# A change to a kernel

A Trainium2 kernel in raw Bass. Each change is traced through the code before it is run; then its result is given, and at the end why.

## The inputs

The reference program's inputs, by name, type and shape:

~~~text
x: float32 [16, 128, 256]
ctx_1024: float32 [16, 128, 256]
mask_1x1xSxS2_if1: int32 [1, 1, 128, 128]
mask_BxSxS2_fk0: float32 [16, 128, 128]
g_xattn: float32 [2]
g_ffn: float32 [2]
L0_xattn_Wq: float32 [256, 256]
L0_xattn_bq: float32 [256]
L0_xattn_Wk: float32 [256, 256]
L0_xattn_bk: float32 [256]
L0_xattn_Wv: float32 [256, 256]
L0_xattn_bv: float32 [256]
L0_xattn_Wo: float32 [256, 256]
L0_xattn_bo: float32 [256]
L0_ffn_Wg: float32 [8, 256, 256]
L0_ffn_Wu: float32 [8, 256, 256]
L0_ffn_Wd: float32 [8, 256, 256]
L0_ffn_Wr: float32 [256, 8]
L0_ffn_temperature: float32 [1]
L1_xattn_Wq: float32 [256, 256]
L1_xattn_bq: float32 [256]
L1_xattn_Wk: float32 [256, 256]
L1_xattn_bk: float32 [256]
L1_xattn_Wv: float32 [256, 256]
L1_xattn_bv: float32 [256]
L1_ffn_wg: float32 [256, 8]
L1_ffn_w1: float32 [8, 256, 1024]
L1_ffn_w2: float32 [8, 1024, 256]
~~~

## The kernel

This version passes the check below. Parts that the changes do not touch are left out, as marked.

~~~python
import math
from contextlib import ExitStack
import numpy as np
import concourse.bass as bass
from concourse import mybir
ALU = mybir.AluOpType
ACT = mybir.ActivationFunctionType
AX = mybir.AxisListType
F32 = mybir.dt.float32
F32R = mybir.dt.float32r
BF16 = mybir.dt.bfloat16
I32 = mybir.dt.int32
P = 128
B, S, D = 16, 128, 256
K2 = D // P
H, DH = 16, 16
T = B * S
GB = 4
G = B // GB
GT = GB * S
UNITS = 2 * B
E = 8
# ... lines 23 to 26 left out
NH = B // 2
PARTS = 4
# ... lines 29 to 31 left out
ROW = D + 4
# ... lines 33 to 40 left out
C_ID, C_TRI, C_ODD, C_IDX, C_REV, C_TOK, C_OWN, C_END = 0, 128, 256, 257, 257 + 128, 257 + 256, 257 + 272, 257 + 288
# ... lines 42 to 56 left out
        self.sem, self.per = sem, per
# ... lines 58 to 68 left out
        self.last = 0
# ... lines 70 to 73 left out
def block_kernel(nc, x, ctxT, maskf, mask0, gx, gf, wa0, bcols, bv0, bo0, w0, wrs, temp, wa1, bv1,
                 w1, w2, const, out, slots, kept):
    with ExitStack() as ctx:
        def sem(name):
            return ctx.enter_context(nc.semaphore(name))
        def sb(name, cols, dt=F32):
            return ctx.enter_context(nc.sbuf_tensor(name, [P, cols], dt))
        psum = ctx.enter_context(nc.psum_tensor("psum", [P, 8, 512], F32))
        ps = psum
        MX, ST, TL, GA, UP, DN = 0, 2, 4, 5, 6, 7
        x_all = sb("x_all", B * ROW).rearrange("p (t c) -> p t c", c=ROW)
        cst = sb("cst", C_N)
        ident = cst[:, C_ID:C_ID + P]
        neg_ident = sb("neg_ident", P)
        parity = sb("parity", 2)
        ones_r = sb("ones_r", P, F32R)
# ... lines 90 to 98 left out
        wr_raw = sb("wr_raw", 2 * K2 * E).rearrange("p (l k n) -> p l k n", l=2, k=K2)
# ... lines 100 to 122 left out
        wr = [w.rearrange("p (l k n) -> p l k n", l=2, k=K2) for w in pair(2 * K2 * P)]
# ... lines 124 to 142 left out
        def fcut(cols):
            wat[0] += cols
            assert wat[0] <= WORK, wat
            return work[:, wat[0] - cols:wat[0]]
# ... lines 147 to 185 left out
        p1T = fcut(GT).rearrange("p (b q) -> p b q", b=GB)
        lg1T = fcut(GT)
# ... lines 188 to 194 stand in the diff
        xn_a = [fcut(D) for _ in range(GB)]
        stB = fcut(6 * GB).rearrange("p (n s) -> p n s", s=6)
# ... lines 197 to 202 left out
        raw4 = [fcut(4096).rearrange("p (a n) -> p a n", a=2) for _ in range(2)]
        xd = [fcut(D) for _ in range(2)]
# ... lines 205 to 209 left out
        def reciprocal_root(dve, step, var, r, t):
            step(dve.tensor_scalar(t, var, EPS, None, ALU.add))
            step(dve.tensor_scalar(r.bitcast(I32), t.bitcast(I32), -0.5, float(0x5f3759df), ALU.mult, ALU.add))
            for _ in range(3):
                step(dve.tensor_tensor(u := scratch[:, 0:r.shape[1]], r, r, ALU.mult))
                step(dve.scalar_tensor_tensor(u, u, -0.5, t, ALU.mult, ALU.mult))
                step(dve.scalar_tensor_tensor(r, u, 1.5, r, ALU.add, ALU.mult))
        def alone(eng):
            eng.sem_inc(s_passed, 1)
        s_mask0 = sem("mask0_loaded")
        s_const, s_small, s_bias = sem("const_loaded"), sem("small_loaded"), sem("column_biases_loaded")
# ... lines 221 to 223 left out
        s_setup = Steps(sem("vector_setup_step"), 0)
        s_wa_hi, s_wa_lo = sem("attn_weights_high"), sem("attn_weights_low")
# ... lines 226 to 231 stand in the diff
        k_hi, k_lo, k_m = sem("k_high"), sem("k_low"), sem("k_masked")
        v_ok = sem("v_ready")
# ... lines 234 to 253 left out
        def signal(name, per):
            sg[name] = Signal(sem(name), per)
# ... lines 256 to 268 stand in the diff
        s1, s1m, m1 = sem("scores1_ready"), sem("scores1_masked"), sem("max1_ready")
        e1 = sem("probs1_ready")
        t1, p1_ok = sem("probs1_transposed"), sem("probs1T_ready")
        a1 = sem("attn1_ready")
        x3 = sem("x3_ready")
        l1, l1c, l1t = sem("logits1_ready"), sem("logits1_copied"), sem("logits1_transposed")
        ex1, r1e = sem("gate_shift_ready"), sem("gate_exp_ready")
        oh1, loc1, dest = sem("onehot_ready"), sem("places_ready"), sem("rows_ready")
        s_xs = [sem(f"{n}_slots_loaded") for n in ("first", "second", "other")]
        s_raw4 = [sem(f"expert1_weights_loaded{i}") for i in range(2)]
        w4_hi, w4_l1, w4_l2 = signal("expert1_high", 4), signal("expert1_w1_low", 2), signal("expert1_w2_low", 2)
# ... lines 280 to 305 left out
        def routed_at(b):
            return b // GB - 1 if b % GB == 0 and 0 < b // GB <= G else None
        def norm_at(b):
            if routed_at(b) is not None:
                h = b // 2 + 2
            elif b % 2 and routed_at(b - 1) is None:
# ... lines 312 to 315 left out
        def runs(n):
            return 0 <= n < NF
# ... lines 318 to 324 stand in the diff
                sp.dma_start(c_half[h % 2], ctxT[:, h * HT:(h + 1) * HT].rearrange("(k p) t -> p k t", p=P)
                             ).then_inc(s_c[h % 2], 16)
            def weights(m):
                sp.dma_start(wa0_raw[:, m, :, :], wa0[m].rearrange("(k p) n -> p k n", p=P)).then_inc(s_waraw[m], 16)
            def x_load(i, a, z):
                sp.dma_start(x_all[:, a:z, 0:D], x[a:z].rearrange("b s d -> s b d")).then_inc(s_x[i], 16)
# ... lines 331 to 344 left out
            for i, b in enumerate((bv0, bo0, bv1)):
                sp.dma_start(biasr[:, i * D:(i + 1) * D], b.rearrange("(a d) -> a d", a=1).to_broadcast([P, D])
                             ).then_inc(s_small, 16)
            sp.dma_start(wr_raw, wrs.rearrange("l (k p) e -> p l k e", p=P)).then_inc(s_small, 16)
            for a, i, n in ((gx, 0, 2), (gf, 2, 2), (temp, 4, 1)):
                sp.dma_start(scal[:, i:i + n], a.rearrange("(a d) -> a d", a=1).to_broadcast([P, n])
                             ).then_inc(s_small, 16)
# ... lines 352 to 386 left out
            def base_out(g):
                sp.wait_ge(x3, GB * g + GB)
# ... lines 389 to 451 left out
        def _(act):
# ... lines 453 to 524 left out
            def normalise_a(g):
                act.wait_ge(sa, g + 1)
                if g:
                    act.wait_ge(nat, GB * g)
                else:
                    act.wait_ge(x1t, B)
                for t in range(g * GB, (g + 1) * GB):
                    act.activation(xn_a[t % GB], x_all[:, t, 0:D], ACT.Identity, bias=shiftA[:, t:t + 1], scale=rstdA[:, t:t + 1]
                                   ).then_inc(na, 1)
            def ctx3_high(g):
                act.wait_ge(s_c3, g * 16 + 16)
                if g:
                    act.wait_ge(pk3, 2 * g)
                    act.wait_ge(pv3, 2 * g)
                act.activation(cT[0], c_in, ACT.Copy).then_inc(c3_hi, 1)
# ... lines 540 to 576 left out
            def logits_copy(g):
# ... lines 578 to 580 left out
                act.activation(lgT[0:E, :], ps[0:E, MX, :], ACT.Copy).then_inc(lgc, 1)
            for b in range(GB, STEPS):
                fa, fb = experts_of(b)
                nxt = (b + 1) // 2 + 1
                ahead, group, chosen = nxt < NH, routed_at(b), routed_at(b - 1)
# ... lines 586 to 630 left out
                if group is not None:
                    sigmoid_exp(group)
            w4_hi.credit(act)
            def split(g, i, a):
                act.wait_ge(s_raw4[i], 32 * g + 32)
                if not isinstance(g, int) or (g, i) != (0, 0):
                    act.wait_ge(d4.sem, d4.before(g, i + 1))
                act.activation(w4[i][0][:, a, :], raw4[i][:, a, :], ACT.Copy).then_inc(w4_hi.sem, 1)
            def xa_high(g):
                for c in range(2):
                    act.wait_ge(nat, GB * g + 2 * c + 2)
# ... lines 642 to 654 stand in the diff
                    if g:
                        act.wait_ge(a1, 2 * g)
                    act.activation(v1[:, 2 * c:2 * c + 2, :], ps[:, 2 + c, :].rearrange("p (b n) -> p b n", b=2), ACT.Copy
                                   ).then_inc(v1_ok, 1)
            def k1_evict(g):
                for m in range(2):
                    act.wait_ge(pk3, 2 * g + m + 1)
                    if g:
                        act.wait_ge(s1, g)
                    act.activation(k1[:, m, :], ps[:, m, :], ACT.Identity, bias=biasc[:, 6 + m:7 + m]).then_inc(k1_ok, 1)
            def q1_evict(g):
                for m in range(2):
                    act.wait_ge(pq3, 2 * g + m + 1)
                    act.activation(q1[:, m, :], ps[:, m, :], ACT.Identity, bias=bq1s[:, m:m + 1], scale=1.0 / 16
                                   ).then_inc(q1_ok, 1)
            def exponentials1(g):
                act.wait_ge(m1, g + 1)
                if g:
                    act.wait_ge(x3, GB * g)
                for b in range(GB):
                    act.activation(sc1[:, b, :], sc1[:, b, :], ACT.Exp, bias=nmax[:, b:b + 1], accum_out=sum1[:, b:b + 1]
                                   ).then_inc(e1, 1)
            def probs_copy(g):
                act.wait_ge(t1, g + 1)
                if g:
                    act.wait_ge(a1, 2 * g)
                act.activation(p1T, ps[:, 4, :].rearrange("p (b q) -> p b q", b=GB), ACT.Copy).then_inc(p1_ok, 1)
            def xb_high(g):
                for c in range(2):
                    act.wait_ge(nbt, GB * g + 2 * c + 2)
                    if g:
                        act.wait_ge(l1, g)
                    act.activation(two_seqs(xnT_b[0], c), in_bank(mix_banks(g) + c), ACT.Copy).then_inc(nb_hi, 1)
            def logits1_copy(g):
                act.wait_ge(l1, g + 1)
                if g:
                    act.wait_ge(l1t, g)
                act.activation(lg1T[0:E, :], ps[0:E, gate_bank(g), :], ACT.Copy).then_inc(l1c, 1)
            def gate_exp(g):
                act.wait_ge(ex1, g + 1)
                act.activation(r3[3], r3[2], ACT.Exp).then_inc(r1e, 1)
# ... lines 696 to 713 left out
            exponentials1(0)
            silu(28, 0)
            xa_high(1)
            h_high(28, 0)
            probs_copy(0)
            silu(28, 1)
            ctx3_high(1)
            h_high(28, 1)
            silu(29, 0)
            h_high(29, 0)
# ... lines 724 to 730 stand in the diff
            silu(30, 1)
            logits1_copy(0)
            h_high(30, 1)
            k1_evict(1)
            silu(31, 0)
            gate_exp(0)
            h_high(31, 0)
            q1_evict(1)
            silu(31, 1)
            normalise_a(2)
# ... lines 741 to 775 stand in the diff
                act.wait_ge(xd_t.sem, xd_t.now(g, i + 1))
                act.wait_ge(h1.sem, h1.before(g, 8 * i + 8))
# ... lines 778 to 790 left out
            def turn(g, last):
                for i in range(2):
                    nxt = (g, 1) if i == 0 else (g + 1, 0)
                    more = i == 0 or not last
# ... lines 795 to 809 left out
        def _(dve):
            su = s_setup
            def step(ins):
                dve.wait_ge(vs.sem, vs.done(ins))
            def weights_low(n):
                m = ORDER0[n]
                dve.wait_ge(s_wa_hi, n + 1)
                dve.tensor_tensor(wa[1][:, m, :, :], wa0_raw[:, m, :, :], wa[0][:, m, :, :], ALU.subtract).then_inc(s_wa_lo, 1)
# ... lines 818 to 840 left out
            def small_ready():
# ... lines 842 to 845 left out
                dve.wait_ge(su.sem, su.last)
# ... lines 847 to 849 left out
            def moments0(h):
# ... lines 851 to 853 left out
                dve.wait_ge(vs.sem, vs.last)
# ... lines 855 to 908 left out
            def o_low(b):
                dve.wait_ge(oT_hi, b + 1)
                dve.tensor_tensor(oT[1], front(TL), oT[0], ALU.subtract).then_inc(oT_lo, 1)
# ... lines 912 to 914 left out
            def add_residual(b):
# ... lines 916 to 918 left out
                dve.scalar_tensor_tensor(xo, ps[:, TL, 256:512], tgate[:, 0:1], xo, ALU.mult, ALU.add).then_inc(x1, 1)
# ... lines 920 to 934 left out
            def x1_low(b):
                dve.wait_ge(x1_hi, b + 1)
                sel = slice(b % GB * P, (b % GB + 1) * P)
                dve.tensor_tensor(xnF[b // GB % 2][1][:, :, sel], front(x1_bank(b)), xnF[b // GB % 2][0][:, :, sel],
                                  ALU.subtract).then_inc(x1_lo, 1)
# ... lines 940 to 944 left out
            def h_low(n, m):
                i = 2 * n + m
                dve.wait_ge(hh, i + 1)
                dve.tensor_tensor(hT[n % 2][1][:, m, :], gu[i % 2], hT[n % 2][0][:, m, :], ALU.subtract).then_inc(hl, 1)
            def accumulate(n, half):
# ... lines 950 to 955 left out
                for j in range(2):
                    t = 2 * half + j
                    ins = dve.scalar_tensor_tensor(x_all[:, g * GB + t, 0:D], ps[:, DN, j * D:(j + 1) * D],
# ... lines 959 to 965 left out
            def over_e(col):
                return col.rearrange("p (t o) -> p t o", o=1).to_broadcast([P, GB, E])
# ... lines 968 to 975 left out
            def routing_z(g):
                dve.wait_ge(lgt, g + 1)
# ... lines 978 to 983 stand in the diff
                seq(dve.scalar_tensor_tensor(rt[6], rt[1], 0.0, rt[6], ALU.is_le, ALU.mult))
                dve.wait_ge(r_inh, g + 1)
                seq(dve.tensor_scalar(rt[2], rt[2], 1.0, None, ALU.add))
                seq(dve.reciprocal(rt[2], rt[2]))
                seq(dve.tensor_scalar(rt[2], rt[2], -GOLD, None, ALU.add))
                dve.scalar_tensor_tensor(rt[3], rt[2], -1.0, rt[2], ALU.mult, ALU.max).then_inc(r_dist, 1)
            def zones(g):
                dve.wait_ge(r_in, g + 1)
                seq(dve.tensor_tensor(rt[4], rt[4], rt[6], ALU.mult))
                seq(dve.tensor_reduce(rs[0], r[4], AX.X, ALU.add))
# ... lines 994 to 1010 left out
            def stats_a(g, col):
                dve.wait_ge(ac, 2 * E * (g + 1))
                for b in range(GB):
                    vs.done(dve.bn_stats(stA[:, col + b, :], x_all[:, g * GB + b, 0:D]))
            def moments_a(g, col):
                dve.wait_ge(vs.sem, vs.last)
                for b in range(GB):
                    vs.done(dve.bn_aggr(mvA[:, g * GB + b, :], stA[:, col + b, :]))
                dve.wait_ge(vs.sem, vs.last)
            def root_a(first, groups):
                sel = slice(first * GB, (first + groups) * GB)
                reciprocal_root(dve, step, mvA[:, sel, 1:2].rearrange("p n o -> p (n o)"), rstdA[:, sel],
                                newtonA[:, 0:groups * GB])
                dve.scalar_tensor_tensor(shiftA[:, sel], mvA[:, sel, 0:1].rearrange("p n o -> p (n o)"), -1.0, rstdA[:, sel],
                                         ALU.mult, ALU.mult).then_inc(sa, groups)
# ... lines 1026 to 1036 left out
            dve.wait_ge(su.sem, su.last)
# ... lines 1038 to 1042 left out
            dve.wait_ge(s_small, 16 * 7)
# ... lines 1044 to 1073 left out
            for b in range(GB, STEPS):
                fa, fb = experts_of(b)
                nxt = (b + 1) // 2 + 1
                ahead, group, chosen = nxt < NH, routed_at(b), routed_at(b - 1)
# ... lines 1078 to 1140 left out
                    else:
                        q_low(nxt, TL)
                if runs(fb):
# ... lines 1144 to 1149 stand in the diff
                    else:
                        v_add(nxt, TL)
                if runs(fb):
                    h_low(fb, 1)
                if group is not None:
                    distance(group)
                if runs(fb - 1):
                    accumulate(fb - 1, 1)
            def xa_low(g):
                for c in range(2):
                    dve.wait_ge(na_hi, 2 * g + c + 1)
                    dve.tensor_tensor(two_seqs(xnT[1], c), in_bank(2 + c), two_seqs(xnT[0], c), ALU.subtract
                                      ).then_inc(na_lo, 1)
            def mask_and_max(g):
# ... lines 1164 to 1174 left out
            def attention_gates(g):
                dve.wait_ge(e1, GB * g + GB)
                step(dve.reciprocal(gsc, sum1))
                step(dve.tensor_scalar(gsc, gsc, tgate[:, 1:2], None, ALU.mult))
            def add_attention(g):
                for b in range(GB):
                    dve.wait_ge(a1, 2 * g + b // 2 + 1)
                    dve.wait_ge(xv, g * GB + b + 1)
                    xo = x_all[:, g * GB + b, 0:D]
                    dve.scalar_tensor_tensor(xo, ps[:, mix_banks(g) + b // 2, (b % 2) * D:(b % 2 + 1) * D], gsc[:, b:b + 1],
                                             xo, ALU.mult, ALU.add).then_inc(x3, 1)
            def moments_b(g):
                dve.wait_ge(x3, GB * g + GB)
                for b in range(GB):
                    vs.done(dve.bn_stats(stB[:, b, :], x_all[:, g * GB + b, 0:D]))
                dve.wait_ge(vs.sem, vs.last)
                for b in range(GB):
                    vs.done(dve.bn_aggr(mvB[:, b, :], stB[:, b, :]))
                dve.wait_ge(vs.sem, vs.last)
            def root_b(g):
                sel = slice(g * GB, (g + 1) * GB)
                r = x_all[:, sel, D:D + 1].rearrange("p n o -> p (n o)")
                reciprocal_root(dve, step, mvB[:, :, 1:2].rearrange("p n o -> p (n o)"), r, newtonB)
                dve.scalar_tensor_tensor(x_all[:, sel, D + 1:D + 2], mvB[:, :, 0:1], -1.0, x_all[:, sel, D:D + 1],
                                         ALU.mult, ALU.mult).then_inc(sb_ok, 1)
            def xb_low(g):
                for c in range(2):
                    dve.wait_ge(nb_hi, 2 * g + c + 1)
                    dve.tensor_tensor(two_seqs(xnT_b[1], c), in_bank(mix_banks(g) + c), two_seqs(xnT_b[0], c), ALU.subtract
                                      ).then_inc(nb_lo, 1)
            top, rank, gate, row, place = (r3s[i] for i in range(5))
            def over8(col):
                return col.rearrange("p (t o) -> p t o", o=1).to_broadcast([P, GB, E])
            def pick_expert(g):
                lp = ps[:, gate_bank(g), 0:GB * E].rearrange("p (b e) -> p b e", e=E)
                dve.wait_ge(l1t, g + 1)
                step(dve.tensor_reduce(top, lp, AX.X, ALU.max))
                step(dve.tensor_tensor(r3[0], lp, over8(top), ALU.is_equal))
                step(dve.tensor_tensor(r3[0], r3[0], cst[:, C_REV:C_REV + GB * E].rearrange("p (b e) -> p b e", e=E), ALU.mult))
# ... lines 1214 to 1222 stand in the diff
                dve.wait_ge(r1e, g + 1)
                step(dve.tensor_reduce(gate, r3[3], AX.X, ALU.add))
                step(dve.reciprocal(gate, gate))
                step(dve.tensor_scalar(x_all[:, g * GB:(g + 1) * GB, D + 2:D + 3], gate.rearrange("p (b o) -> p b o", o=1),
                                       tgate[:, 3:4], None, ALU.mult))
            def pick_place(g):
                dve.wait_ge(loc1, g + 1)
                step(dve.tensor_tensor(r3[1], ps[:, gate_bank(g), GB * E:2 * GB * E].rearrange("p (b e) -> p b e", e=E),
                                       oh_b[:, :, :], ALU.mult))
                step(dve.tensor_reduce(place, r3[1], AX.X, ALU.add))
                step(dve.tensor_tensor(row, row, place, ALU.add))
                step(dve.scalar_tensor_tensor(row, place, float(CAP), row, ALU.is_lt, ALU.mult))
                dve.tensor_tensor(tok_idx[:, g * GB:(g + 1) * GB], row, cst[:, C_OWN + g * GB:C_OWN + (g + 1) * GB], ALU.add
                                  ).then_inc(dest, 1)
# ... lines 1237 to 1293 left out
            slot_and_gate(0)
            h_mult(31, 1)
            pick_place(0)
# ... lines 1297 to 1299 left out
            accumulate(31, 1)
            mask_and_max(1)
# ... lines 1302 to 1335 stand in the diff
                                      ).then_inc(xd_ok.sem, 1)
            def slots_low(g, i):
                dve.wait_ge(di_hi.sem, di_hi.now(g, i + 1))
                dve.tensor_tensor(slot_cols(diT[i][1]), in_bank(6 + i), slot_cols(diT[i][0]), ALU.subtract
                                  ).then_inc(di_lo.sem, 1)
            def split_w2(g, i):
                dve.wait_ge(w4_hi.sem, w4_hi.now(g, 2 * i + 2))
                dve.tensor_tensor(w4[i][1][:, 1, :], raw4[i][:, 1, :], w4[i][0][:, 1, :], ALU.subtract).then_inc(w4_l2.sem, 1)
            def hidden_low(g, i, f):
                dve.wait_ge(h1_hi.sem, h1_hi.now(g, 8 * i + f + 1))
                dve.scalar_tensor_tensor(h4[i][1][:, f, :], ps[:, f % 4, 0:CAP], 0.0, h4[i][0][:, f, :], ALU.max, ALU.subtract
                                         ).then_inc(h1_lo.sem, 1)
            def rows_out(g, i, last):
# ... lines 1349 to 1356 left out
                for j in range(2):
# ... lines 1358 to 1360 left out
                    ins = dve.scalar_tensor_tensor(yo[i][j], ps[:, 4 if last and j else 4 + i, j * D:(j + 1) * D], row[:, D + 2:D + 3],
                                                   row[:, 0:D], ALU.mult, ALU.add)
                    ins.then_inc(y4.sem if j else ds4.sem, 1)
            def turn(g, last):
                for i in range(2):
                    nxt = (g, 1) if i == 0 else (g + 1, 0)
                    more = i == 0 or not last
                    for f in range(8):
                        hidden_low(g, i, f)
                    if more:
                        slots_low(*nxt)
                        split_w2(*nxt)
                    rows_out(g, i, last and i == 1)
# ... lines 1374 to 1379 stand in the diff
        @block.tensor
        def _(pe):
            THREE = ((0, 0), (0, 1), (1, 0))
            def product(dst, left, right, last_of=None):
                n = 0
                for k in range(K2):
                    for i, j in THREE:
                        mm = pe.matmul(dst, left(i, k), right(j, k), start=(n == 0), stop=(n == 3 * K2 - 1))
                        n += 1
                return mm
# ... lines 1390 to 1395 left out
            def v_project(h, bank):
                pe.wait_ge(c_lo, h + 1)
                for s in range(2):
                    mm = product(ps[:, bank, s * D:(s + 1) * D], lambda i, k: cH[h % 2][i][:, k, s * P:(s + 1) * P],
                                 lambda j, k: wa[j][:, 2, k, :])
                mm.then_inc(pj_v, 1)
            def xn_transpose(h, bank):
                pe.wait_ge(ln0, 2 * h + 2)
                for s in range(2):
                    for k in range(K2):
                        mm = pe.transpose(ps[:, bank, s * 256 + k * P:s * 256 + (k + 1) * P], xn0[s][:, k * P:(k + 1) * P], ident)
                mm.then_inc(xt_tr, 1)
# ... lines 1408 to 1412 left out
            def hide_for_max(u):
                if u:
# ... lines 1415 to 1420 stand in the diff
            def hide_shifted(u):
                if u:
                    pe.wait_ge(ex, u)
                for j in range(2):
                    pe.matmul(ps[:, ST + j, :], ident_b[:, :], hide[:, 1:2, :].to_broadcast([P, 4, P]), start=True, stop=False,
                              skip_group_check=True)
            def scores_for_max(u):
# ... lines 1428 to 1432 left out
                for m in range(2):
                    for j in range(2):
                        r = 32 * (2 * gp + j)
                        mm = pe.matmul(ps[:, MX + j, m * 256:(m + 1) * 256], qT[h % 2][r:r + 32, m, t:t + P],
                                       kM[h % 2][r:r + 32, m, :, t:t + P], start=False, stop=True, skip_group_check=True)
                mm.then_inc(sc_q, 1)
# ... lines 1439 to 1451 left out
            def shift(u):
                pe.wait_ge(dg, u + 1)
                for j in range(2):
                    mm = pe.matmul(ps[:, ST + j, :], ones_r[:, :], diag[:, 4 * j:4 * j + 4, :],
                                   start=False, stop=True, skip_group_check=True)
                mm.then_inc(sc_k, 1)
# ... lines 1458 to 1465 left out
            def values(b):
# ... lines 1467 to 1477 left out
                for gp in range(2):
                    for j in range(2):
                        c = 2 * gp + j
                        for s in range(4):
                            head = (s // 2) * 8 + c * 2 + s % 2
                            mm = pe.matmul(ps[32 * s:32 * s + 32, TL, c * P:(c + 1) * P], v0[h % 2][:, b % 2, head, :],
                                           probs[gp][:, 4 * j + s, :], start=True, stop=True, skip_group_check=True)
                mm.then_inc(pv, 1)
            def o_transpose(b):
                pe.wait_ge(o_raw, b + 1)
                for c in range(4):
                    mm = pe.transpose(ps[:, TL, c * P:(c + 1) * P], oT_raw[:, c, :], ident)
                mm.then_inc(o_tr, 1)
            def o_back(b):
                pe.wait_ge(o_n, b + 1)
                for k in range(K2):
                    mm = pe.transpose(ps[:, TL, k * P:(k + 1) * P], o_tok[:, k * P:(k + 1) * P], ident)
                mm.then_inc(o_nt, 1)
# ... lines 1496 to 1498 left out
            def x1_transpose(b):
# ... lines 1500 to 1502 left out
                for k in range(K2):
                    mm = pe.transpose(ps[:, x1_bank(b), k * P:(k + 1) * P], xn1[:, k * P:(k + 1) * P], ident)
                mm.then_inc(x1t, 1)
# ... lines 1506 to 1522 left out
            def down(n, half):
# ... lines 1524 to 1531 left out
                for j in range(2):
                    t = 2 * half + j
                    mm = product(ps[:, DN, j * D:(j + 1) * D], lambda a, k: hT[n % 2][a][:, k, t * P:(t + 1) * P],
                                 lambda c, k: w2s[n % 2][c][:, GU + k * D:GU + (k + 1) * D])
                mm.then_inc(dn, 1)
# ... lines 1537 to 1544 stand in the diff
            pe.wait_ge(s_wa_lo, 1)
            k_project(0, GA)
            pe.wait_ge(s_const, 16)
# ... lines 1548 to 1593 left out
            for b in range(GB, STEPS):
# ... lines 1595 to 1622 left out
                group = routed_at(b)
# ... lines 1624 to 1659 left out
            def transposes3(g, xn3, bank, ready, done):
                for b in range(GB):
                    pe.wait_ge(ready, GB * g + b + 1)
                    for k in range(K2):
                        mm = pe.transpose(ps[:, bank + b // 2, (b % 2) * 256 + k * P:(b % 2) * 256 + (k + 1) * P],
                                          xn3[b][:, k * P:(k + 1) * P], ident)
                    mm.then_inc(done, 1)
            def k1_project(g):
                pe.wait_ge(c3_hi, g + 1)
                pe.wait_ge(c3_lo, g + 1)
                if g == 0:
                    pe.wait_ge(r_z, G)
# ... lines 1672 to 1680 left out
            def xa_transpose(g):
                if g:
                    pe.wait_ge(v1_ok, 2 * g)
                transposes3(g, xn_a, 2, na, nat)
            def v1_project(g):
                pe.wait_ge(c3_hi, g + 1)
                pe.wait_ge(c3_lo, g + 1)
                pe.wait_ge(na_hi, 2 * g + 2)
                pe.wait_ge(na_lo, 2 * g + 2)
                for c in range(2):
                    for i in range(2):
                        b = 2 * c + i
                        mm = product(ps[:, 2 + c, i * D:(i + 1) * D], lambda i, k: cT[i][:, k, b * P:(b + 1) * P],
                                     lambda j, k: wa[j][:, 2, k, :])
                    mm.then_inc(pv3, 1)
            def q1_project(g):
                pe.wait_ge(na_hi, 2 * g + 2)
                pe.wait_ge(na_lo, 2 * g + 2)
                pe.wait_ge(k1_ok, 2 * g + 2)
                for m in range(2):
                    product(ps[:, m, :], lambda i, k: wa[i][:, 0, k, m * P:(m + 1) * P], lambda j, k: xnT[j][:, k, :]
                            ).then_inc(pq3, 1)
            def scores1(g):
                pe.wait_ge(q1_ok, 2 * g + 2)
                if g == 1:
                    pe.wait_ge(dest, 1)
                elif g:
                    pe.wait_ge(p1_ok, g)
                for b in range(GB):
                    for k in range(2):
                        mm = pe.matmul(ps[:, 4, b * P:(b + 1) * P], q1[:, k, b * P:(b + 1) * P], k1[:, k, b * P:(b + 1) * P],
                                       start=(k == 0), stop=(k == 1))
                mm.then_inc(s1, 1)
            def probs_transpose(g):
                for b in range(GB):
                    pe.wait_ge(e1, GB * g + b + 1)
                    mm = pe.transpose(ps[:, 4, b * P:(b + 1) * P], sc1[:, b, :], ident)
                mm.then_inc(t1, 1)
            def attend(g):
# ... lines 1720 to 1724 left out
                for b in range(GB):
                    mm = pe.matmul(ps[:, mix_banks(g) + b // 2, (b % 2) * D:(b % 2 + 1) * D], p1T[:, b, :], v1[:, b, :],
                                   start=True, stop=True)
# ... lines 1728 to 1739 stand in the diff
                for b in range(GB):
                    mm = pe.transpose(ps[:, gate_bank(g), b * E:(b + 1) * E], lg1T[0:E, b * P:(b + 1) * P], ident[0:E, 0:E])
                mm.then_inc(l1t, 1)
            def places(g):
                pe.wait_ge(oh1, g + 1)
                place = ps[:, gate_bank(g), GB * E:2 * GB * E].rearrange("p (b e) -> p b e", e=E)
                pe.matmul(place, tri_b[:, :], oh_b[:, :, :], start=True, stop=False)
                for b in range(GB - 1):
                    pe.matmul(place[:, b + 1:GB, :], ones_b[:, :], oh_b[:, b:b + 1, :].to_broadcast([P, GB - 1 - b, E]),
                              start=False, stop=False, skip_group_check=True)
                pe.matmul(place, ones_b[:, :], ones_before[:, :].rearrange("p (o e) -> p o e", o=1).to_broadcast([P, GB, E]),
                          start=False, stop=True).then_inc(loc1, 1)
# ... lines 1752 to 1791 left out
            q1_project(1)
            gate_up(31, 1)
            down(30, 1)
            scores1(1)
# ... lines 1796 to 1799 left out
            pe.wait_ge(ac, 2 * NF)
            def keep_warm(n):
# ... lines 1802 to 1839 stand in the diff
                pe.wait_ge(xd_ok.sem, xd_ok.now(g, 2 * i + 2))
                pe.wait_ge(di_lo.sem, di_lo.before(g, i + 1))
                for j in range(2):
                    for k in range(K2):
                        mm = pe.transpose(ps[:, 6 + i, j * 256 + k * P:j * 256 + (k + 1) * P], xd[j][:, k * P:(k + 1) * P], ident)
                mm.then_inc(xd_t.sem, 1)
            def hidden(g, i, f):
                n = 8 * i + f
                if f == 0:
# ... lines 1849 to 1851 left out
                    pe.wait_ge(w4_l1.sem, w4_l1.now(g, i + 1))
# ... lines 1853 to 1855 left out
            def down4(g, i, last):
                pe.wait_ge(w4_hi.sem, w4_hi.now(g, 2 * i + 2))
                pe.wait_ge(w4_l2.sem, w4_l2.now(g, i + 1))
# ... lines 1859 to 1861 left out
                for j in range(2):
                    bank = 4 if last and j else 4 + i
                    for f in range(8):
                        if j == 0:
                            pe.wait_ge(h1_lo.sem, h1_lo.now(g, 8 * i + f + 1))
                        for n, (a, b) in enumerate(THREE):
                            mm = pe.matmul(ps[:, bank, j * D:(j + 1) * D], h4[i][a][:, f, j * P:(j + 1) * P],
                                           w4[i][b][:, 1, f * D:(f + 1) * D], start=(f == 0 and n == 0), stop=(f == 7 and n == 2))
                    if last and j == 0:
                        mm.then_inc(d4_first, 1)
                mm.then_inc(d4.sem, 1)
# ... lines 1873 to 1884 left out
        def _(pool):
            for s in (w4_l1, out_left):
                s.credit(pool)
            def ctx0_low(h):
                pool.wait_ge(c_hi, h + 1)
                pool.tensor_tensor(cH[h % 2][1], c_half[h % 2], cH[h % 2][0], ALU.subtract).then_inc(c_lo, 1)
# ... lines 1891 to 1905 left out
            def split_parts(n, a, z, high, low):
                i, step = n % 2, (z - a) // PARTS
                for c in range(a, z, step):
                    pool.tensor_copy(w2s[i][0][:, c:c + step], raw[i][:, c:c + step]).then_inc(high, 1)
# ... lines 1910 to 1924 left out
            def router_ready():
                pool.wait_ge(s_small, 16 * 7)
# ... lines 1927 to 1935 stand in the diff
            ctx0_low(0)
            pool.wait_ge(s_const, 16)
# ... lines 1938 to 1942 left out
            for b in range(STEPS):
# ... lines 1944 to 1962 left out
                if b == 2:
                    pool.wait_ge(s_fill, 1)
                    pool.dma_start(slots[0:T, :].rearrange("(t p) c -> p t c", p=P),
                                   fill[:, :].rearrange("p (o c) -> p o c", o=1).to_broadcast([P, T // P, ROW])
                                   ).then_inc(s_disp, 16)
# ... lines 1968 to 1982 left out
            pool.tensor_tensor(wa[1][:, 0:3, :, :], wa1_raw, wa[0][:, 0:3, :, :], ALU.subtract).then_inc(s_wa1_lo, 1)
            def split_w1(g, i):
                pool.wait_ge(w4_hi.sem, w4_hi.now(g, 2 * i + 1))
                pool.tensor_tensor(w4[i][1][:, 0, :], raw4[i][:, 0, :], w4[i][0][:, 0, :], ALU.subtract).then_inc(w4_l1.sem, 1)
            def ctx_low(g):
                pool.wait_ge(c3_hi, g + 1)
                pool.tensor_tensor(cT[1], c_in, cT[0], ALU.subtract).then_inc(c3_lo, 1)
            def dispatch(g):
                pool.wait_ge(dest, g + 1)
                for t in range(g * GB, g * GB + GB):
                    pool.indirect_dma_start(out=slots[:, :], out_offset=bass.IndirectOffsetOnAxis(ap=tok_idx[:, t:t + 1], axis=0),
                                            in_=x_all[:, t, :], in_offset=None).then_inc(s_disp, 16)
            def value_bias(g):
                pool.wait_ge(s_bo, 2)
                for t in range(g * GB, (g + 1) * GB):
                    pool.wait_ge(na, t + 1)
                    pool.tensor_tensor(x_all[:, t, 0:D], x_all[:, t, 0:D], bv1r, ALU.add).then_inc(xv, 1)
            ctx_low(0)
            value_bias(0)
            value_bias(1)
            ctx_low(1)
            value_bias(2)
# ... lines 2005 to 2015 stand in the diff
                for j, rows in enumerate((ds4, y4)):
                    pool.wait_ge(rows.sem, rows.now(g, i + 1))
                    alone(pool)
# ... lines 2019 to 2022 left out
            def rows_have_left(g, i):
                pool.wait_ge(s_sc[i], 32 * g + 32)
                alone(pool)
                pool.sem_inc(out_left.sem, 1)
# ... lines 2027 to 2071 left out
~~~

## The check

Each version is built for the chip and then run in the instruction-level simulator with its race detector on. The run must end, and the outputs must be finite and agree with the reference within bounds. A version can fail by a data race, a semaphore race, a deadlock, NaN or inf, wrong values, a read of memory that it has not written, or a refusal by the build. The simulator fills memory that was never written with NaN and refuses most reads of bytes that still belong to an earlier tile.

## Change 1, to the kernel above

~~~diff
--- before.py
+++ after.py
@@ -188,7 +188,6 @@
         r3 = [fcut(GB * E).rearrange("p (b e) -> p b e", b=GB) for _ in range(4)]
         r3s = [fcut(GB) for _ in range(5)]
         counted = fcut(E)
-        xn_b = [fcut(D) for _ in range(GB)]
         nmax, sum1, gsc = fcut(GB), fcut(GB), fcut(GB)
         assert wat[0] <= fmark + 4096
         wat[0] = fmark + 4096
@@ -226,6 +225,7 @@
         s_bo = sem("bias_gated")
         s_tanh, s_fill, s_wr = sem("tanh_ready"), sem("fill_ready"), sem("router_weights_split")
         s_wr0 = sem("router_weights_high")
+        s_wsum, s_wc = sem("router_weights_summed"), sem("second_router_weights_step")
         c_hi, c_lo = sem("ctx_high"), sem("ctx_low")
         ln0, xt_tr, xt_hi, xt_lo = sem("xn_ready"), sem("xn_transposed"), sem("xnT_high"), sem("xnT_low")
         pj_k, pj_v, pj_q = sem("k_projected"), sem("v_projected"), sem("q_projected")
@@ -256,13 +256,13 @@
             return sg[name]
         s_c3, s_m3, s_wa1, s_base = sem("ctx3_loaded"), sem("mask_loaded"), sem("wa1_loaded"), sem("base_out_written")
         s_wa1_hi, s_wa1_lo = sem("wa1_high"), sem("wa1_low")
-        s_disp = sem("rows_dispatched")
+        s_disp, s_sent = sem("rows_dispatched"), sem("last_rows_sent")
         c3_hi, c3_lo = sem("ctx3_high"), sem("ctx3_low")
         sa, sb_ok = sem("xn2_scale_ready"), sem("xn3_scale_ready")
         xv = sem("x_with_value_bias")
         na, nat = sem("xn2_ready"), sem("xn2_transposed")
         na_hi, na_lo = sem("xn2T_high"), sem("xn2T_low")
-        nb, nbt = sem("xn3_ready"), sem("xn3_transposed")
+        nbt = sem("x3_transposed")
         nb_hi, nb_lo = sem("xn3T_high"), sem("xn3T_low")
         pk3, pv3, pq3 = sem("k1_projected"), sem("v1_projected"), sem("q1_projected")
         k1_ok, v1_ok, q1_ok = sem("k1_ready"), sem("v1_ready"), sem("q1_ready")
@@ -318,7 +318,7 @@
         def mix_banks(g):
             return 0 if g == 0 else 6
         def gate_bank(g):
-            return 4 if g == 0 else 5
+            return (4, 5, 5, 1)[g]
         @block.sync
         def _(sp):
             def ctx0_load(h):
@@ -642,13 +642,6 @@
                     if g:
                         act.wait_ge(pq3, 2 * g)
                     act.activation(two_seqs(xnT[0], c), in_bank(2 + c), ACT.Copy).then_inc(na_hi, 1)
-            def normalise_b(g):
-                act.wait_ge(sb_ok, g + 1)
-                if g:
-                    act.wait_ge(nbt, GB * g)
-                for t in range(g * GB, (g + 1) * GB):
-                    act.activation(xn_b[t % GB], x_all[:, t, 0:D], ACT.Identity, bias=x_all[:, t, D + 1:D + 2],
-                                   scale=x_all[:, t, D:D + 1]).then_inc(nb, 1)
             def v1_evict(g):
                 for c in range(2):
                     act.wait_ge(pv3, 2 * g + c + 1)
@@ -724,7 +717,6 @@
             silu(29, 1)
             v1_evict(1)
             h_high(29, 1)
-            normalise_b(0)
             xb_high(0)
             silu(30, 0)
             h_high(30, 0)
@@ -741,35 +733,33 @@
             h_high(31, 1)
             ctx3_high(2)
             exponentials1(1)
-            def turn3(ga, gb):
-                more = ga is not None and ga + 1 < G
-                probs_copy(gb)
-                if ga is None:
-                    act.wait_ge(a1, 2 * G)
-                    split(0, 0, 0)
-                    split(0, 0, 1)
-                else:
-                    q1_evict(ga)
-                    if more:
-                        normalise_a(ga + 1)
-                    v1_evict(ga)
-                normalise_b(gb)
-                xb_high(gb)
-                if more:
-                    ctx3_high(ga + 1)
-                logits1_copy(gb)
-                if ga is not None:
-                    exponentials1(ga)
-                gate_exp(gb)
-                if more:
-                    xa_high(ga + 1)
-                if more:
-                    k1_evict(ga + 1)
             xa_high(2)
             k1_evict(2)
-            turn3(2, 1)
-            turn3(3, 2)
-            turn3(None, 3)
+            probs_copy(1)
+            q1_evict(2)
+            xb_high(1)
+            normalise_a(3)
+            v1_evict(2)
+            ctx3_high(3)
+            exponentials1(2)
+            logits1_copy(1)
+            probs_copy(2)
+            xa_high(3)
+            gate_exp(1)
+            k1_evict(3)
+            q1_evict(3)
+            xb_high(2)
+            exponentials1(3)
+            v1_evict(3)
+            logits1_copy(2)
+            probs_copy(3)
+            gate_exp(2)
+            xb_high(3)
+            logits1_copy(3)
+            gate_exp(3)
+            act.wait_ge(a1, 2 * G)
+            split(0, 0, 0)
+            split(0, 0, 1)
             for s in (di_hi, h1_hi):
                 s.credit(act)
             def slots_high(g, i):
@@ -978,6 +968,14 @@
                 if g:
                     dve.wait_ge(s_wexp, g)
                 dve.tensor_scalar(rt[1], ps[:, MX + 1, 0:GB * E], scal[:, 5:6], -80.0, ALU.mult, ALU.max).then_inc(r_z, 1)
+            def router_centred():
+                dve.wait_ge(s_wsum, 1)
+                sums = ps[:, MX + 1, 64:64 + E].rearrange("p (o e) -> p o e", o=1).to_broadcast([P, K2, E])
+                dve.scalar_tensor_tensor(wr_raw[:, 1, :, :], sums, -1.0 / D, wr_raw[:, 1, :, :], ALU.mult, ALU.add).then_inc(s_wc, 1)
+                dve.wait_ge(s_wc, 1)
+                dve.tensor_copy(wr[0][:, 1, :, 0:E], wr_raw[:, 1, :, :]).then_inc(s_wc, 1)
+                dve.wait_ge(s_wc, 2)
+                dve.tensor_tensor(wr[1][:, 1, :, 0:E], wr_raw[:, 1, :, :], wr[0][:, 1, :, 0:E], ALU.subtract).then_inc(s_wc, 1)
             def distance(g):
                 dve.wait_ge(r_z, g + 1)
                 seq(dve.tensor_scalar(rt[6], rt[1], Z_LO, None, ALU.is_ge))
@@ -1144,6 +1142,8 @@
                     h_mult(fb, 1)
                 if group is not None:
                     routing_z(group)
+                if group == 0:
+                    router_centred()
                 if ahead:
                     if b % 2:
                         xn_low(nxt, TL)
@@ -1214,9 +1214,11 @@
                 step(dve.tensor_reduce(rank, r3[0], AX.X, ALU.max))
                 if g:
                     dve.wait_ge(loc1, g)
-                dve.tensor_tensor(r3[2], lp, over8(top), ALU.subtract).then_inc(ex1, 1)
-                dve.wait_ge(ex1, g + 1)
+                step(dve.tensor_tensor(r3[2], lp, over8(top), ALU.subtract))
                 dve.tensor_tensor(oh_b[:, :, :], r3[0], over8(rank), ALU.is_equal).then_inc(oh1, 1)
+                dve.wait_ge(sb_ok, g + 1)
+                dve.tensor_tensor(r3[2], r3[2], x_all[:, g * GB:(g + 1) * GB, D:D + 1].to_broadcast([P, GB, E]), ALU.mult
+                                  ).then_inc(ex1, 1)
             def slot_and_gate(g):
                 dve.wait_ge(oh1, g + 1)
                 step(dve.scalar_tensor_tensor(row, rank, -float(CAP), cst[:, C_END + g * GB:C_END + (g + 1) * GB], ALU.mult, ALU.add))
@@ -1302,34 +1304,41 @@
             def first_split(a, done):
                 dve.wait_ge(w4_hi.sem, w4_hi.now(0, a + 1))
                 dve.tensor_tensor(w4[0][1][:, a, :], raw4[0][:, a, :], w4[0][0][:, a, :], ALU.subtract).then_inc(done, 1)
-            def turn3(ga, gb):
-                more = ga is not None and ga + 1 < G
-                if more:
-                    stats_a(ga + 1, 0)
-                    moments_a(ga + 1, 0)
-                    root_a(ga + 1, 1)
-                attention_gates(gb)
-                add_attention(gb)
-                moments_b(gb)
-                root_b(gb)
-                if ga is not None:
-                    mask_and_max(ga)
-                xb_low(gb)
-                if ga is None:
-                    first_split(0, w4_l1.sem)
-                pick_expert(gb)
-                slot_and_gate(gb)
-                pick_place(gb)
-                if more:
-                    xa_low(ga + 1)
             xa_low(2)
-            turn3(2, 1)
-            turn3(3, 2)
-            turn3(None, 3)
+            stats_a(3, 0)
+            moments_a(3, 0)
+            root_a(3, 1)
+            attention_gates(1)
+            add_attention(1)
+            moments_b(1)
+            xb_low(1)
+            mask_and_max(2)
+            root_b(1)
+            xa_low(3)
+            pick_expert(1)
+            slot_and_gate(1)
+            pick_place(1)
+            attention_gates(2)
+            add_attention(2)
+            moments_b(2)
+            xb_low(2)
+            mask_and_max(3)
+            root_b(2)
+            pick_expert(2)
+            attention_gates(3)
+            add_attention(3)
+            slot_and_gate(2)
+            pick_place(2)
+            moments_b(3)
+            xb_low(3)
+            root_b(3)
+            pick_expert(3)
+            slot_and_gate(3)
+            pick_place(3)
             for s in (xd_ok, di_lo, w4_l2, h1_lo, y4, ds4, idx4):
                 s.credit(dve)
-            dve.wait_ge(s_disp, 16 * B + 16)
-            first_split(1, w4_l2.sem)
+            dve.wait_ge(s_sent, 1)
+            first_split(0, w4_l1.sem)
             def first_slots_norm():
                 for j in range(2):
                     dve.tensor_scalar(xd[j], xs[:, j, 0:D], xs[:, j, D:D + 1], xs[:, j, D + 1:D + 2], ALU.mult, ALU.add
@@ -1374,6 +1383,7 @@
             dve.wait_ge(s_xs[0], 16)
             first_slots_norm()
             slots_low(0, 0)
+            first_split(1, w4_l2.sem)
             with dve.Fori(0, E // 2 - 1) as g:
                 turn(g, False)
             turn(E // 2 - 1, True)
@@ -1415,6 +1425,7 @@
                     pe.wait_ge(mx_ok, u)
                 if u % 8 == 3 and u > 8:
                     pe.wait_ge(r_z, u // 8)
+                    pe.wait_ge(s_wc, 1)
                 for j in range(2):
                     pe.matmul(ps[:, MX + j, :], ident_b[:, :], hide[:, 0:1, :].to_broadcast([P, 4, P]), start=True, stop=False,
                               skip_group_check=True)
@@ -1537,8 +1548,16 @@
             def logits0(g):
                 pe.wait_ge(mx_ok, min(UNITS, 2 * GB * (g + 1) + 3))
                 product(ps[:, MX, :], lambda i, k: wr[i][:, 0, k, :], lambda j, k: xnF[g % 2][j][:, k, :]).then_inc(lg, 1)
+            def router_sums():
+                pe.wait_ge(s_small, 16 * 7)
+                for c in range(K2):
+                    mm = pe.matmul(ps[:, MX + 1, 64:64 + E], ones_r[:, :].bitcast(F32), wr_raw[:, 1, c, :], start=(c == 0),
+                                   stop=(c == K2 - 1))
+                mm.then_inc(s_wsum, 1)
             def logits0_transpose(g):
                 pe.wait_ge(lgc, g + 1)
+                if g == 0:
+                    router_sums()
                 for t in range(GB):
                     mm = pe.transpose(ps[:, MX + 1, t * E:(t + 1) * E], lgT[0:E, t * P:(t + 1) * P], ident[0:E, 0:E])
                 mm.then_inc(lgt, 1)
@@ -1728,12 +1747,14 @@
                     if b % 2:
                         mm.then_inc(a1, 1)
             def xb_transpose(g):
-                transposes3(g, xn_b, mix_banks(g), nb, nbt)
+                transposes3(g, [x_all[:, g * GB + b, 0:D] for b in range(GB)], mix_banks(g), x3, nbt)
             def logits1(g):
                 pe.wait_ge(nb_hi, 2 * g + 2)
                 pe.wait_ge(nb_lo, 2 * g + 2)
-                if g > 1:
-                    pe.wait_ge(dest, g)
+                if g == 0:
+                    pe.wait_ge(s_wc, 3)
+                if g == 2:
+                    pe.wait_ge(dest, 2)
                 product(ps[:, gate_bank(g), :], lambda i, k: wr[i][:, 1, k, :], lambda j, k: xnT_b[j][:, k, :]).then_inc(l1, 1)
             def logits1_transpose(g):
                 pe.wait_ge(l1c, g + 1)
@@ -1802,38 +1823,39 @@
                 for _ in range(n):
                     pe.matmul(ps[:, 0, :], ident_b[:, :], hide[:, 0:1, :].to_broadcast([P, 4, P]), start=True, stop=True,
                               skip_group_check=True)
-            def turn3(ga, gb):
-                more, last = ga is not None and ga + 1 < G, ga is None
-                probs_transpose(gb)
-                if last:
-                    keep_warm(2)
-                attend(gb)
-                if last:
-                    keep_warm(22)
-                else:
-                    q1_project(ga)
-                    v1_project(ga)
-                    scores1(ga)
-                xb_transpose(gb)
-                if more:
-                    xa_transpose(ga + 1)
-                else:
-                    keep_warm(5)
-                logits1(gb)
-                if not more:
-                    keep_warm(2)
-                logits1_transpose(gb)
-                if more:
-                    k1_project(ga + 1)
-                else:
-                    keep_warm(4)
-                places(gb)
             xa_transpose(2)
             k1_project(2)
-            turn3(2, 1)
-            turn3(3, 2)
-            turn3(None, 3)
-            keep_warm(44)
+            probs_transpose(1)
+            attend(1)
+            q1_project(2)
+            xb_transpose(1)
+            v1_project(2)
+            scores1(2)
+            logits1(1)
+            xa_transpose(3)
+            probs_transpose(2)
+            logits1_transpose(1)
+            k1_project(3)
+            attend(2)
+            places(1)
+            q1_project(3)
+            xb_transpose(2)
+            scores1(3)
+            v1_project(3)
+            logits1(2)
+            probs_transpose(3)
+            logits1_transpose(2)
+            keep_warm(2)
+            attend(3)
+            places(2)
+            xb_transpose(3)
+            keep_warm(8)
+            logits1(3)
+            keep_warm(2)
+            logits1_transpose(3)
+            keep_warm(6)
+            places(3)
+            keep_warm(48)
             for s in (xd_t, h1, d4):
                 s.credit(pe)
             def slots_transposed(g, i):
@@ -1927,9 +1949,9 @@
                 for i in range(2):
                     pool.memset(wr[i].bitcast(F32), 0.0).then_inc(s_wr0, 1)
                 pool.wait_ge(s_wr0, 2)
-                pool.tensor_copy(wr[0][:, :, :, 0:E], wr_raw).then_inc(s_wr0, 1)
+                pool.tensor_copy(wr[0][:, 0, :, 0:E], wr_raw[:, 0, :, :]).then_inc(s_wr0, 1)
                 pool.wait_ge(s_wr0, 3)
-                pool.tensor_tensor(wr[1][:, :, :, 0:E], wr_raw, wr[0][:, :, :, 0:E], ALU.subtract).then_inc(s_wr, 1)
+                pool.tensor_tensor(wr[1][:, 0, :, 0:E], wr_raw[:, 0, :, :], wr[0][:, 0, :, 0:E], ALU.subtract).then_inc(s_wr, 1)
             def x_with_bias(b):
                 pool.wait_ge(ln0, b + 1)
                 pool.tensor_tensor(x_all[:, b, 0:D], x_all[:, b, 0:D], bo0r, ALU.add).then_inc(xb_ok, 1)
@@ -2005,11 +2027,13 @@
             pool.wait_ge(s_disp, 16)
             ctx_low(2)
             dispatch(0)
+            ctx_low(3)
             value_bias(3)
-            ctx_low(3)
             dispatch(1)
             dispatch(2)
             dispatch(3)
+            alone(pool)
+            pool.sem_inc(s_sent, 1)
             def scatter(g, i):
                 pool.wait_ge(idx4.sem, idx4.now(g, i + 1))
                 alone(pool)
~~~

### Trace

1. The hunks in order.
- `xn_b` leaves `work`.
- New semaphores `s_wsum`, `s_wc`, `s_sent`; `nb` goes.
- `gate_bank` becomes (4, 5, 5, 1).
- ACT: `normalise_b` goes, with its waits on `sb_ok` and `nbt`; `turn3` is flattened and both `split` calls move to the end.
- DVE: new `router_centred` reads bank `MX + 1` = 1 and rewrites `wr_raw[:, 1]` and `wr[i][:, 1]`; it is called at `group == 0`.
- DVE: `pick_expert` scales `r3[2]` by `x_all[..., D]` after a wait on `sb_ok`.
- DVE: order flattened; the wait on `s_disp` becomes a wait on `s_sent`; both `first_split` calls move later.
- PE: `hide_for_max` waits `s_wc >= 1`; new `router_sums`; `xb_transpose` reads `x_all` on `x3`; `logits1` waits change; order flattened.
- POOL: `router_ready` splits layer 0 only; `ctx_low(3)` moves ahead of `value_bias(3)`; `s_sent` rises after `dispatch(3)`.

2. `router_sums`. It writes `ps[:, 1, 64:72]` with `start=(c == 0)`, after `s_small >= 112`, which covers the `wr_raw` load. Both operands are F32, one through `bitcast`; PSUM is the target. The transposes that follow write columns 0:32 of bank 1 and accumulate nothing, so cleared bits cost nothing. The writer of `ones_r` is left out. Earlier readers of bank 1 are closed by `mx_ok` in `logits0`, whose `lgc` result is awaited just before.

3. Bank 1 against `router_centred`. PE writes the sums, then the transposes, then raises `lgt`. DVE runs `routing_z(0)` with `wait_ge(lgt, 1)` first, so all PE writes to bank 1 are complete at the read. The next PE write is `hide_for_max`. `logits0(0)` waits `mx_ok >= 11`, and u = 11 meets `u % 8 == 3 and u > 8`, where `s_wc >= 1` now holds PE until the first instruction completes. The operand has one PSUM input. The three DVE instructions are chained by `s_wc` 1, 2, 3, and `logits1(0)` waits for 3. The in-place write of `wr_raw[:, 1]` follows PE's read through `s_wsum`; POOL now reads only layer 0. The POOL memset of `wr` raises `s_wr0` before the layer-0 split, which `logits0(0)` consumes; the wait on `s_wr` is left out.

4. The arithmetic. Logits were ((x − μ)·rstd)·W. With W' = W − colmean(W), x·W' = x·W − μ·ΣW, the centred product. `sums` holds ΣW over both k chunks on every partition and is scaled by `-1.0 / D`. The argmax is unchanged by rstd > 0, and `r3[2]` is multiplied by rstd before the `Exp`. The values agree, provided no left-out line scales `wr_raw` later.

5. `pick_expert`. The subtract is a `step`, and `sb_ok >= g + 1` covers `root_b(g)`, which precedes `pick_expert(g)` for g = 1, 2, 3. Does the write of `r3[2]` follow `gate_exp(g - 1)`? `slot_and_gate(g - 1)` waits `r1e >= g` and stands before `pick_expert(g)` each time: pick 1, slot 1, pick 2, slot 2, pick 3. Does `gate_exp(3)` overwrite `r3[3]` under `slot_and_gate(2)`? It waits `ex1 >= 4`, raised after that stepped reduce. `top` and `rank` are rewritten only in the next pick, after slot g.

6. `xb_transpose` waits `x3 >= 4g + b + 1`, the last write of row b, columns 0:D. For g = 1, b = 0 (`x3 >= 5`) it writes bank 6 columns 0:256. `add_attention(1)` for b = 1 reads `ps[:, 6, 256:512]` and raises `x3` to 6 only afterwards. Does anything keep PE off bank 6 during that read? Before the change `nb` followed `sb_ok`, which followed `moments_b` with `x3 >= 4g + 4`. That chain went with `normalise_b`. Now `transposes3` holds only `pe.wait_ge(ready, GB * g + b + 1)`. So PE's write of bank 6 for b = 0 is unordered with DVE's read of the other half of bank 6 for b = 1; b = 2 against b = 3 repeats this in bank 7. The bytes are disjoint: transpose b overwrites just the half that DVE finished at `x3 = 4g + b + 1`. The Trainium skill, page "PSUM — Partial Sum Buffer", states that two engines on one bank and quadrant collide even on disjoint columns. All 128 partitions are used here.

7. Could an earlier PE wait close step 6? For g = 1 PE runs `attend(1)`, `q1_project(2)`, `xb_transpose(1)`. `q1_project(2)` waits `na_hi`, `na_lo`, `k1_ok`; `xa_low(2)` and `k1_evict(2)` come before `add_attention(1)` and `probs_copy(1)`, so they say nothing of `x3`. For g = 2, `q1_project(3)` needs `xa_low(3)`, issued before `add_attention(2)`; `places(1)` needs `oh1 >= 2`, also earlier. For g = 3, `places(2)` needs `oh1 >= 3` from `pick_expert(2)`, which precedes `add_attention(3)`. No printed wait orders the pair. The PE calls for g = 0 (banks 0 and 1) are left out. This is a bank conflict for groups 1 to 3, and PE released at `x3 = 13` starts just as DVE begins b = 1.

8. Bank 1 as `gate_bank(3)`. `logits1(3)` must follow `q1_evict(3)`; `scores1(3)` waited `q1_ok >= 8` earlier on PE. `keep_warm` writes bank 0 only; its first call follows the same wait. `logits1(1)` into bank 5 follows `pe.wait_ge(ac, 2 * NF)`. `logits1(2)` waits `dest >= 2`, raised by `pick_place(1)`. Closed.

9. Cycles. PE `xb_transpose(1)` needs `add_attention(1)`, which needs `attend(1)` and `xv`, both earlier. ACT `xb_high(1)` precedes `v1_evict(2)`, matching PE. `probs_copy(2)` needs `probs_transpose(2)`, after `xa_transpose(3)`, which needs `normalise_a(3)` and `v1_ok >= 6`, both earlier on ACT. POOL `ctx_low(3)` needs `ctx3_high(3)`, which needs `pv3 >= 6`, free of later POOL work. `exponentials1(3)` needs `x3 >= 12`, ahead of `mask_and_max(3)`. `logits1_copy(2)` follows `v1_evict(3)` as on PE. The printed waits form no cycle.

10. Banks 6 and 7 reuse. `attend(2)` must follow `xb_low(1)`: `logits1(1)` waited `nb_hi`, `nb_lo >= 4` earlier. `attend(3)` follows `logits1(2)` likewise. `scores1(3)` waits `p1_ok >= 3`.

11. `s_sent`. It is a sequencer increment after `dispatch(3)` is issued, not a DMA completion. DVE's next work, `first_split(0, ...)`, touches `w4` and `raw4`, which the dispatch DMAs do not read. `first_slots_norm` stands behind `s_xs[0]`; the waits of that load are left out. `first_split(1, ...)` waits `w4_hi` itself, and `down4` waits `w4_l2`.

12. Weighing. The router centring, the counts and the new orders close. The open finding is step 6: unordered PE writes and DVE reads in one PSUM bank, first met among printed lines at group 1 in bank 6, present on every schedule as a missing order. The bytes are disjoint, so the values may be right, and whether the detector reports by bank or by byte the Trainium skill does not say. The check lists bank conflicts under data races, so the forecast is a data race, with a pass as the next most likely outcome.

Verdict before the run: it fails with a data race (chance of passing: 40 in 100).

### Result

The version failed with a data race.

~~~text
PsumBankConflict: PSUM bank conflict (core 0): PE WRITE(psum) and the earlier DVE READ(psum) both use PSUM bank 6, partitions 0-31, and nothing orders them: the earlier instruction is DVE instruction #1029 and engine PE is only synchronized with DVE instructions through #1028.
Prior Instruction I-3804 : DVE TensorScalarPtr wait:S[x_with_value_bias]>=6 out=[dt.float32@x_all_set+1300:[[4160, 128], [1, 256]]] in=[dt.float32@psum_set+3328:[[4096, 128], [1, 256]], dt.float32@work_set+6821:[[11712, 128], [1, 1]], dt.float32@x_all_set+1300:[[4160, 128], [1, 256]]] op0=AluOpType.mult reverse0=False op1=AluOpType.add reverse1=False apply_transpose=False is_tensor_scalar_addr=False is_scalar_tensor_tensor=True is_tensor_tensor_scan=False negate_second_output=False  update:S[x3_ready]++1
Current Instruction I-8333 :  PE Matmult wait:S[x3_ready]>=5 out=[dt.float32@psum_set+3072:[[4096, 128], [1, 128]]] in=[dt.float32@cst_set:[[561, 128], [1, 128]], dt.float32@x_all_set+1040:[[4160, 128], [1, 128]]] start_tensor_calc=True stop_tensor_calc=True is_transpose=True tile_size=(128, 128) tile_position=(0, 0) 
~~~

## Trying a fix

Step 6 found it: I-8333, transpose b = 0 of group 1, runs on `x3` >= 5 while DVE #1029 (I-3804, `xv` >= 6) still reads the other half of bank 6. The shared wait in `transposes3` must count both reads of a bank, for every group.

~~~diff
--- before.py
+++ after.py
@@ -1679,5 +1679,5 @@
             def transposes3(g, xn3, bank, ready, done):
                 for b in range(GB):
-                    pe.wait_ge(ready, GB * g + b + 1)
+                    pe.wait_ge(ready, GB * g + b // 2 * 2 + 2)
                     for k in range(K2):
                         mm = pe.transpose(ps[:, bank + b // 2, (b % 2) * 256 + k * P:(b % 2) * 256 + (k + 1) * P],
~~~

Both transposes of a bank now wait for `x3` at 4g + 2 or 4g + 4, after DVE's last `add_attention` read there. `attend(g)` has already issued all four products, so no cycle arises; `xa_transpose` only waits for one more `na` that ACT gives unconditionally. No count or space changes. The risk is a second fault in the flattened orders or in the left-out calls for group 0, which the first message hid; the printed waits show none. Chance of passing: 80 in 100.

The patched version passed the check.

The run confirms that the patch closes the conflict; the patched version was not run on a chip. It cures the fault, and gives up overlapping a bank's first transpose with DVE's second add there. "The shared wait in `transposes3` must count" is too strong: by the printed code a wait in `xb_transpose` would do and spare `xa_transpose` the later `na`. "Runs on `x3` >= 5 while DVE #1029 [...] still reads" also says more than the message, which reports that nothing orders the two accesses, not that they overlapped in time. "`attend(g)` has already issued" rests, for group 0, on left-out calls.

## Why change 1 failed

The rule goes by bank and quadrant, not by bytes; the message and the page cited in step 6 agree on it. The passing kernel kept PE off the bank because `normalise_b` raised `nb` only after `sb_ok`, itself behind the wait in `moments_b`. By that page a chip would be harmed where the two accesses overlap: an error status and mostly wrong read data (not run).

The trace in hindsight. Steps 6 and 7 decided it.

In step 12 the inference "The bytes are disjoint, so the values may be right" does not hold for a chip: by the page cited in step 6, colliding readers mostly get wrong data at disjoint columns too. Its open question about the detector is settled by the message, which names a bank and a range of partitions. Step 12 is also false in "The check lists bank conflicts under data races": the check printed above names data races but no bank conflicts, and the result shows that one counts as a data race.

Steps 2 (writer of `ones_r`), 3 (wait on `s_wr`), 4 (`wr_raw` scaling) and 11 (the `s_xs[0]` load) rested on left-out lines; the patched version keeps that code and passed the check. The PE calls for group 0 remain unprinted.

To carry over. When a stage between a PSUM reader and the next writer of that bank is removed and the writer waits per row instead, check that the wait value covers the reader's last read of that bank in the quadrants being written, whatever its columns, not only of the columns being overwritten.
